# Token stack of state-space, attention and gated feed-forward layers with normalization

A Trainium2 kernel in raw Bass, and a series of changes to it. Each change is traced through the code, then its result is given.

The kernel runs a stack of phases over 1024 tokens: a state-space scan, grouped attention, and two gated feed-forward layers, each followed by `finish_phase`. `finish_phase` walks eight tiles of 128 tokens; in projecting calls the tensor engine accumulates a tile into `ps_y[s]`, with `s` alternating between two PSUM banks. The vector engine takes mean and variance into columns of `small`, gpsimd raises the variance to the power -0.5, and the normalized tile is added to `M.x`. Unless the call stores its output, the new `M.x` tile is normalized again, transposed into `ps_t[s]` and split into `M.xh` and `M.xl`. In `finish_phase` every engine runs its own unrolled sequence of steps, ordered against the others by counting semaphores, most of which rise once per tile.

## The inputs

The reference program's inputs, by name, type and shape:

~~~text
L0_attn_hidden_states: float32 [4, 256, 512]
L0_attn_W_in: float32 [2048, 512]
L0_attn_conv_w: float32 [1024, 4]
L0_attn_conv_b: float32 [1024]
L0_attn_W_x: float32 [64, 1024]
L0_attn_W_dt: float32 [1024, 32]
L0_attn_b_dt: float32 [1024]
L0_attn_A_log: float32 [1024, 16]
L0_attn_D: float32 [1024]
L0_attn_W_out: float32 [512, 1024]
L0_ffn_gate_w: int32 [1376, 512]
L0_ffn_gate_s: float32 [1376]
L0_ffn_up_w: int32 [1376, 512]
L0_ffn_up_s: float32 [1376]
L0_ffn_down_w: int32 [512, 1376]
L0_ffn_down_s: float32 [512]
L1_attn_Wq: float32 [4096, 512]
L1_attn_Wkr: float32 [512, 512]
L1_attn_Wdk: float32 [512, 512]
L1_attn_Wupk: float32 [512, 512]
L1_attn_Wupv: float32 [1024, 512]
L1_attn_Wo: float32 [512, 4096]
L1_ffn_w1: float32 [1792, 512]
L1_ffn_mean_w1: float32 [1792, 512]
L1_ffn_w2: float32 [512, 1792]
L1_ffn_mean_w2: float32 [512, 1792]
L1_ffn_w3: float32 [1792, 512]
L1_ffn_mean_w3: float32 [1792, 512]
~~~

## The kernel

This version passes the check below. Parts that the changes do not touch are left out, as marked.

~~~python
import numpy as np
import concourse.bass as bass
from concourse import mybir
F32 = mybir.dt.float32
F32R = mybir.dt.float32r
I32 = mybir.dt.int32
ALU = mybir.AluOpType
ACT = mybir.ActivationFunctionType
AX_X = mybir.AxisListType.X
P = 128
BATCH, SEQ, DM = 4, 256, 512
TOK = BATCH * SEQ
TT = TOK // P
KM = DM // P
HALF = 512
D_IN, N_ST, K_CONV, RANK = 1024, 16, 4, 32
KI = D_IN // P
NX = RANK + 2 * N_ST
F0 = 11
F1 = 14
FF0, FF1 = 1376, 1792
HEADS, GROUPS, HD = 32, 8, 128
HPG = HEADS // GROUPS
QT = SEQ // P
ROPE_HALF = 32
RMS_EPS, LN_EPS = 1e-6, 1e-5
N_DIFF = FF1 * DM
DIFF_COLS = N_DIFF // P
NEG = -1.0e30
C_ID, C_COS, C_SIN = 0, P, P + SEQ
C_COSK, C_SINK, C_MASK, C_END = P + 2 * SEQ, P + 3 * SEQ, P + 4 * SEQ, 2 * P + 4 * SEQ
V_CW = 0
V_CB = V_CW + KI * K_CONV
V_BDT = V_CB + KI
V_AL = V_BDT + KI
V_D = V_AL + BATCH * KI * N_ST
V_END = V_D + BATCH * KI
N_SUMS = 8
KB = 1024
class Places:
    def __init__(self, nc, tag, start, end):
        self.nc, self.tag, self.at, self.end = nc, tag, start, end
    def __call__(self, name, shape, dt=F32):
        size = int(np.prod(shape[1:])) * 4
        t = self.nc.alloc_sbuf_tensor_at(f"{self.tag}_{name}", list(shape), dt, offset=self.at)
        self.at += (size + 31) // 32 * 32
        assert self.at <= self.end, (self.tag, name, self.at - self.end)
        return t
class Stretches:
    def __init__(self, nc, *stretches):
        self.places = [Places(nc, f"stretch{i}", a, b) for i, (a, b) in enumerate(stretches)]
    def __call__(self, name, shape, dt=F32):
        size = int(np.prod(shape[1:])) * 4
        for p in self.places:
            if p.at + size <= p.end:
                return p(name, shape, dt)
        raise ValueError(f"no room for {name}")
class Signals:
    def __init__(self, nc):
        self.nc, self.held = nc, []
    def __call__(self, name):
        self.held.append(self.nc.alloc_semaphore(name))
        return self.held[-1]
    def close(self):
        self.nc.clear_and_free_semaphores(self.held)
        self.nc.all_engine_barrier()
def at_least(eng, sem, value):
    if isinstance(value, int) and value <= 0:
        return
    eng.wait_ge(sem, value)
def paired_steps(eng, n, step, head=3, tail=0):
    pairs = (n - max(2, tail) - head) // 2
    for i in range(head):
        step(i, i % 2)
    if pairs > 0:
        with eng.Fori(0, pairs) as j:
            step(j * 2 + head, 1)
            step(j * 2 + head + 1, 0)
    for i in range(head + 2 * max(pairs, 0), n):
        step(i, i % 2)
def exists(i, n):
    return not isinstance(i, int) or 0 <= i < n
def f32(ap):
    return ap.bitcast(F32)
def by_batch(ap):
    return ap.rearrange("p (b t) -> p b t", b=BATCH)
def cols(i, width):
    return bass.ds(i * width, width)
def load_inputs(nc, M, x_in, consts):
    signals = Signals(nc)
    loaded = signals("inputs_loaded")
    made = signals("small_consts_made")
    with nc.Block() as block:
        @block.sync
        def _(sp):
            xv = x_in.rearrange("(t p) c -> p t c", p=P)
            sp.dma_start(M.x[:, 0:1, :], xv[:, 0:1, :]).then_inc(loaded, 16)
            sp.wait_ge(loaded, 32)
        @block.scalar
        def _(act):
            act.dma_start(M.const[:, 0:P], consts[:, 0:P]).then_inc(loaded, 16)
        @block.gpsimd
        def _(pool):
            nc.gpsimd.memset(M.half[:, :], -0.5).then_inc(made, 1)
            nc.gpsimd.memset(M.ones[:, :], 1.0).then_inc(made, 1)
            pool.wait_ge(made, 2)
    signals.close()
def finish_phase(nc, tag, M, place, K, hidden=None, gate=None, w_raw=None, acc=None,
                 out_scale=None, last_out=None, norm_only=False, ahead=(), x_loads=()):
    signals = Signals(nc)
    sem = lambda n: signals(f"{tag}_{n}")
    proj = hidden is not None
    split_w, split_wl = sem("w_hi"), sem("w_lo")
    gated, h_hi, h_lo = sem("hidden_gated"), sem("hidden_hi"), sem("hidden_lo")
    y_ready, scaled = sem("y_ready"), sem("y_scaled")
    y_stats, y_moments, y_var, y_rstd, y_normed = (sem("y_stats"), sem("y_moments"), sem("y_var"),
                                                   sem("y_rstd"), sem("y_normed"))
    x_new, x_stats, x_moments, x_var, x_rstd, xn_ready = (sem("x_new"), sem("x_stats"), sem("x_moments"),
                                                          sem("x_var"), sem("x_rstd"), sem("xn_ready"))
    ahead_in, x_in = sem("ahead_in"), [sem(f"x_in{i}") for i in range(len(x_loads))]
    transposed, x_hi, x_lo, stored = sem("transposed"), sem("x_hi"), sem("x_lo"), sem("stored")
    if proj:
        wh = place("wh", [P, K, DM], F32R)
        wl = place("wl", [P, K, DM], F32R)
        hh = [place(f"hh{i}", [P, K, P], F32R) for i in range(2)]
        hl = [place(f"hl{i}", [P, K, P], F32R) for i in range(2)]
        hg = [place(f"hg{i}", [P, K, P]) for i in range(2)] if gate is not None else None
    small = place("small", [P, 2, 32])
    tmp = place("tmp", [P, DM])
    xn = [place(f"xn{i}", [P, DM]) for i in range(2)]
    ident = M.const[:, C_ID:C_ID + P]
    ps_y = [M.ps[:, i, :] for i in range(2)]
    ps_t = [M.ps[:, 2 + i, :] for i in range(2)]
    store = last_out is not None
    lag = 1 if norm_only else 2
    def y_of(t, s):
        if not proj:
            return acc[:, bass.ds(t, 1), :].rearrange("p a c -> p (a c)")
        return tmp[:, :] if out_scale is not None else ps_y[s]
    def x_of(t):
        return M.x[:, t, :]
    with nc.Block() as block:
        @block.sync
        def _(sp):
            for i, (_, dst, src) in enumerate(x_loads):
                sp.dma_start(dst, src).then_inc(x_in[i], 16)
            for dst, src in ahead:
                sp.dma_start(dst, src).then_inc(ahead_in, 16)
            for t in range(TT if store else 0):
                sp.wait_ge(x_new, t + 1)
                sp.dma_start(last_out[t * P:(t + 1) * P, :], M.x[:, t, :]).then_inc(stored, 16)
            if store:
                sp.wait_ge(stored, 16 * TT)
            if ahead:
                sp.wait_ge(ahead_in, 16 * len(ahead))
        @block.tensor
        def _(pe):
            def transposes(t, s):
                at_least(pe, xn_ready, t + 1)
                at_least(pe, x_lo, t - 1)
                for c in range(KM):
                    mm = nc.tensor.transpose(ps_t[s][:, c * P:(c + 1) * P], xn[s][:, c * P:(c + 1) * P], ident)
                mm.then_inc(transposed, 1)
            def step(t, s):
                if proj and t < TT:
                    at_least(pe, h_hi, t + 1)
                    at_least(pe, h_lo, t + 1)
                    at_least(pe, scaled if out_scale is not None else y_normed, t - 1)
                    for k in range(K):
                        if isinstance(t, int) and t == 0:
                            pe.wait_ge(split_w, k + 1)
                            pe.wait_ge(split_wl, k + 1)
                        nc.tensor.matmul(ps_y[s], hh[s][:, k, :], wh[:, k, :], start=(k == 0), stop=False)
                        nc.tensor.matmul(ps_y[s], hh[s][:, k, :], wl[:, k, :], start=False, stop=False)
                        mm = nc.tensor.matmul(ps_y[s], hl[s][:, k, :], wh[:, k, :], start=False, stop=(k == K - 1))
                    mm.then_inc(y_ready, 1)
                if not store and t >= lag:
                    transposes(t - lag, (t - lag) % 2)
            for t in range(TT + (0 if store else lag)):
                step(t, t % 2)
        @block.scalar
        def _(act):
            def hidden_hi(t, s):
                at_least(act, y_ready, t - 1)
                src = hidden(t, s)
                if gate is not None:
                    at_least(act, gated, t + 1)
                    src = hg[s][:, :, :]
                nc.scalar.activation(hh[s][:, :, :], src, ACT.Copy).then_inc(h_hi, 1)
            def x_high(t, s):
                at_least(act, transposed, t + 1)
                nc.scalar.activation(M.xh[:, :, cols(t, P)], ps_t[s].rearrange("p (c q) -> p c q", c=KM), ACT.Copy).then_inc(x_hi, 1)
            def step(t, s):
                if proj and t + 1 < TT:
                    hidden_hi(t + 1, 1 - s)
                if not store and t > lag:
                    x_high(t - lag - 1, (t - lag - 1) % 2)
            if proj:
                hidden_hi(0, 0)
                for k in range(K):
                    nc.scalar.activation(wh[:, k, :], w_raw[:, k, :], ACT.Copy).then_inc(split_w, 1)
            for t in range(TT + (0 if store else lag + 1)):
                step(t, t % 2)
        @block.gpsimd
        def _(pool):
            def gating(t, s):
                if gate is not None and t < TT:
                    at_least(pool, h_lo, t - 1)
                    nc.gpsimd.tensor_tensor(hg[s][:, :, :], hidden(t, s), gate(t, s),
                                            ALU.mult).then_inc(gated, 1)
            def hidden_low(t, s):
                src = hidden(t, s) if gate is None else hg[s][:, :, :]
                at_least(pool, y_ready, t - 1)
                at_least(pool, h_hi, t + 1)
                nc.gpsimd.tensor_tensor(hl[s][:, :, :], src, f32(hh[s][:, :, :]), ALU.subtract).then_inc(h_lo, 1)
            def rstd(var, done, out, t, s, col):
                at_least(pool, var, t + 1)
                nc.gpsimd.tensor_tensor(small[:, s, out:out + 1], small[:, s, col:col + 1], M.half[:, :],
                                        ALU.pow).then_inc(done, 1)
            to_new = 0 if proj or norm_only else 1
            def step(t, s):
                if not norm_only and t < TT:
                    rstd(y_var, y_rstd, 9, t, s, 8)
                if proj and t + 2 < TT:
                    hidden_low(t + 2, s)
                if not store and 0 <= t - to_new < TT:
                    rstd(x_var, x_rstd, 25, t - to_new, (t - to_new) % 2, 24)
                if proj:
                    gating(t + 3, 1 - s)
            if proj:
                gating(0, 0)
                gating(1, 1)
                hidden_low(0, 0)
                hidden_low(1, 1)
                gating(2, 0)
            for t in range(TT + to_new):
                step(t, t % 2)
        @block.vector
        def _(dve):
            def x_norm(t, s):
                at_least(dve, x_rstd, t + 1)
                at_least(dve, transposed, t - 1)
                nc.vector.tensor_scalar(xn[s][:, :], x_of(t), small[:, s, 22:23], small[:, s, 25:26],
                                        ALU.subtract, ALU.mult).then_inc(xn_ready, 1)
            def x_low(t, s):
                dve.wait_ge(x_hi, t + 1)
                nc.vector.tensor_tensor(M.xl[:, :, cols(t, P)], ps_t[s].rearrange("p (c q) -> p c q", c=KM),
                                        f32(M.xh[:, :, cols(t, P)]), ALU.subtract).then_inc(x_lo, 1)
            def y_moments_of(t, s):
                if proj:
                    at_least(dve, y_ready, t + 1)
                y = y_of(t, s)
                if out_scale is not None:
                    at_least(dve, x_new, t)
                    nc.vector.tensor_tensor(y, ps_y[s], out_scale[:, :], ALU.mult).then_inc(scaled, 1)
                    at_least(dve, scaled, t + 1)
                nc.vector.bn_stats(small[:, s, 0:6], y).then_inc(y_stats, 1)
                at_least(dve, y_stats, t + 1)
                nc.vector.bn_aggr(small[:, s, 6:8], small[:, s, 0:6]).then_inc(y_moments, 1)
                at_least(dve, y_moments, t + 1)
                nc.vector.tensor_scalar(small[:, s, 8:9], small[:, s, 7:8], LN_EPS, None, ALU.add).then_inc(y_var, 1)
            def residual(t, s):
                at_least(dve, y_rstd, t + 1)
                at_least(dve, x_new, t)
                nc.vector.tensor_scalar(tmp[:, :], y_of(t, s), small[:, s, 6:7], small[:, s, 9:10],
                                        ALU.subtract, ALU.mult).then_inc(y_normed, 1)
                at_least(dve, y_normed, t + 1)
                nc.vector.tensor_tensor(x_of(t), x_of(t), tmp[:, :], ALU.add).then_inc(x_new, 1)
            def x_moments_of(t, s):
                if not norm_only:
                    at_least(dve, x_new, t + 1)
                for i, (first, _, _) in enumerate(x_loads):
                    if first == t:
                        dve.wait_ge(x_in[i], 16)
                nc.vector.bn_stats(small[:, s, 16:22], x_of(t)).then_inc(x_stats, 1)
                at_least(dve, x_stats, t + 1)
                at_least(dve, xn_ready, t - 1)
                nc.vector.bn_aggr(small[:, s, 22:24], small[:, s, 16:22]).then_inc(x_moments, 1)
                at_least(dve, x_moments, t + 1)
                nc.vector.tensor_scalar(small[:, s, 24:25], small[:, s, 23:24], LN_EPS, None, ALU.add).then_inc(x_var, 1)
            to_new = 0 if proj or norm_only else 1
            to_norm, to_low = to_new + 1, lag + 1
            def step(t):
                if not norm_only and t < TT:
                    y_moments_of(t, t % 2)
                if not (store or norm_only) and 0 <= t - to_norm < TT:
                    x_norm(t - to_norm, (t - to_norm) % 2)
                if 0 <= t - to_new < TT:
                    if not norm_only:
                        residual(t - to_new, (t - to_new) % 2)
                    if not store:
                        x_moments_of(t - to_new, (t - to_new) % 2)
                if norm_only and 0 <= t - to_norm < TT:
                    x_norm(t - to_norm, (t - to_norm) % 2)
                if not store and 0 <= t - to_low < TT:
                    x_low(t - to_low, (t - to_low) % 2)
            if proj:
                for k in range(K):
                    dve.wait_ge(split_w, k + 1)
                    nc.vector.tensor_tensor(wl[:, k, :], w_raw[:, k, :], f32(wh[:, k, :]), ALU.subtract).then_inc(split_wl, 1)
            for t in range(TT + max(to_norm, to_low)):
                step(t)
    signals.close()
def widen_phase(nc, tag, M, place, F, kind, raw_dram, base_dram=None, hidden=None,
                x_conv=None, gate=None, scales=None, coeff=None, second=None, diff=None, raw=None, base=None, ahead=()):
    signals = Signals(nc)
    sem = lambda n: signals(f"{tag}_{n}")
    raw_in, ahead_in = [sem("raw_in0"), sem("raw_in1")], sem("ahead_in")
    w_diff, w_sign, w_full, w_hi, w_lo = (sem("w_diff"), sem("w_sign"), sem("w_full"),
                                                  sem("w_hi"), sem("w_lo"))
    prod, first_done, second_done = sem("products"), sem("first_done"), sem("second_done")
    tap = sem("tap")
    d_in, d_sub, d_abs = [sem("diff_in0"), sem("diff_in1")], sem("diff_sub"), sem("diff_abs")
    WC = 2 * KM * P
    RC = WC + DM if kind == "diff" else WC
    wh = [place(f"wh{i}", [P, 2, KM, P], F32R) for i in range(2)]
    wl = [place(f"wl{i}", [P, 2, KM, P], F32R) for i in range(2)]
    mid = [place(f"mid{i}", [P, TOK]) for i in range(2 if kind != "diff" else 1)]
    if kind == "diff":
        full = [place(f"full{i}", [P, RC]) for i in range(2)]
    if diff is not None:
        DC = DIFF_COLS // N_SUMS
        dw = [place(f"dw{i}", [P, 3, DC]) for i in range(2)]
        dm = [place(f"dm{i}", [P, 3, DC]) for i in range(2)]
        tail = F - N_SUMS + 1
    else:
        tail = 0
    flat = lambda t: t[:, :, :, :].rearrange("p a k o -> p (a k o)")
    ps = [[M.ps[:, 4 * s + 2 * a:4 * s + 2 * a + 2, :].rearrange("p a c -> p (a c)") for a in range(2)] for s in range(2)]
    with nc.Block() as block:
        @block.sync
        def _(sp):
            def step(f, s):
                at_least(sp, w_full if kind == "diff" else w_lo, f - 1)
                if not (isinstance(f, int) and f < 2):
                    sp.dma_start(raw[s][:, :], raw_dram[:, cols(f, RC)]).then_inc(raw_in[s], 16)
                    if kind == "diff":
                        sp.dma_start(base[s][:, :], base_dram[:, cols(f, RC)]).then_inc(raw_in[s], 16)
                if diff is not None and exists(f, N_SUMS):
                    at_least(sp, d_abs, f * 3 - 3)
                    for a, (w, m) in enumerate(diff["pairs"]):
                        sp.dma_start(dw[s][:, a, :], w[:, cols(f, DC)]).then_inc(d_in[s], 16)
                        sp.dma_start(dm[s][:, a, :], m[:, cols(f, DC)]).then_inc(d_in[s], 16)
            paired_steps(sp, F, step, tail=tail)
            for dst, src in ahead:
                sp.dma_start(dst, src).then_inc(ahead_in, 16)
            if ahead:
                sp.wait_ge(ahead_in, 16 * len(ahead))
            if diff is not None:
                sp.wait_ge(d_abs, 3 * N_SUMS)
        @block.tensor
        def _(pe):
            def step(f, s):
                at_least(pe, w_hi, f + 1)
                at_least(pe, w_lo, f + 1)
                at_least(pe, first_done, f - 1)
                at_least(pe, second_done, f - 1)
                for a in range(2):
                    for k in range(KM):
                        for w, x in ((wh, M.xh), (wh, M.xl), (wl, M.xh)):
                            for h in range(2):
                                mm = nc.tensor.matmul(ps[s][a][:, h * HALF:(h + 1) * HALF], w[s][:, a, k, :],
                                                      x[:, k, h * HALF:(h + 1) * HALF],
                                                      start=(k == 0 and w is wh and x is M.xh),
                                                      stop=(k == KM - 1 and w is wl))
                    mm.then_inc(prod, 1)
            paired_steps(pe, F, step)
        @block.scalar
        def _(act):
            def prepare(f, s):
                if kind == "diff":
                    at_least(act, w_diff, f + 1)
                    nc.scalar.activation(full[s][:, :], full[s][:, :], ACT.Sign).then_inc(w_sign, 1)
                    at_least(act, w_full, f + 1)
                    src = full[s][:, 0:WC]
                else:
                    at_least(act, raw_in[s], (f - s) * 8)
                    src = raw[s][:, 0:WC]
                at_least(act, prod, 2 * (f - 1))
                nc.scalar.activation(flat(wh[s]), src, ACT.Copy).then_inc(w_hi, 1)
            def differences(f, s):
                for a in range(3):
                    at_least(act, d_sub, 3 * f + a + 1)
                    nc.scalar.activation(dw[s][:, a, :], dw[s][:, a, :], ACT.Abs,
                                         accum_out=diff["sums"][:, a, bass.ds(f, 1)]).then_inc(d_abs, 1)
            def step(f, s):
                if exists(f + 1, F):
                    prepare(f + 1, 1 - s)
                if diff is not None and exists(f, N_SUMS):
                    differences(f, s)
                if kind == "ssm":
                    at_least(act, prod, 2 * f + 1)
                    at_least(act, first_done, f - 1)
                    nc.scalar.activation(mid[s][:, :], ps[s][0], ACT.Identity, bias=M.vec[:, bass.ds(f + V_CB, 1)],
                                         scale=M.vec[:, bass.ds(f * K_CONV + V_CW + K_CONV - 1, 1)]).then_inc(tap, 1)
                    at_least(act, prod, 2 * f + 2)
                    nc.scalar.activation(gate[:, :, cols(f, SEQ)], by_batch(ps[s][1]),
                                         ACT.Silu).then_inc(second_done, 1)
                    at_least(act, tap, 4 * f + 4)
                    nc.scalar.activation(x_conv[:, :, cols(f, SEQ)], by_batch(mid[s][:, :]),
                                         ACT.Silu).then_inc(first_done, 1)
                else:
                    m = mid[s % len(mid)]
                    at_least(act, prod, 2 * f + 1)
                    at_least(act, second_done, f - len(mid) + 1)
                    sc = scales[0][:, bass.ds(f, 1)] if kind == "int" else 1.0
                    nc.scalar.activation(m[:, :], ps[s][0], ACT.Silu, scale=sc).then_inc(first_done, 1)
            prepare(0, 0)
            paired_steps(act, F, step, tail=tail)
        @block.gpsimd
        def _(pool):
            def lows(f, s):
                if kind == "diff":
                    at_least(pool, w_full, f + 1)
                at_least(pool, w_hi, f + 1)
                src = full[s][:, 0:WC] if kind == "diff" else raw[s][:, 0:WC]
                nc.gpsimd.tensor_tensor(flat(wl[s]), src, f32(flat(wh[s])), ALU.subtract).then_inc(w_lo, 1)
            def difference(f, s):
                at_least(pool, raw_in[s], (f - s) * 16)
                at_least(pool, w_lo, f - 1)
                nc.gpsimd.tensor_tensor(full[s][:, :], raw[s][:, :], base[s][:, :], ALU.subtract).then_inc(w_diff, 1)
            def step(f, s):
                if kind != "int":
                    lows(f, s)
                if kind == "diff" and exists(f + 2, F):
                    difference(f + 2, s)
                if diff is not None and exists(f, N_SUMS):
                    at_least(pool, d_in[s], (f - s) * 48 + 96)
                    for a in range(3):
                        nc.gpsimd.tensor_tensor(dw[s][:, a, :], dw[s][:, a, :], dm[s][:, a, :], ALU.subtract).then_inc(d_sub, 1)
# ... lines 431 to 436 left out
        def _(dve):
            def int_lows(f, s):
                at_least(dve, w_hi, f + 1)
                nc.vector.tensor_tensor(flat(wl[s]), raw[s][:, :], f32(flat(wh[s])), ALU.subtract).then_inc(w_lo, 1)
            def whole(f, s):
                at_least(dve, w_sign, f + 1)
                for a, lo, hi in ((0, 0, WC // 2), (1, WC // 2, WC), (2, WC, RC)):
                    src = full[s][:, lo:hi]
                    dst = second[0][:, bass.ds(f, 1), :].rearrange("p a c -> p (a c)") if a == 2 else src
                    ins = nc.vector.scalar_tensor_tensor(dst, src, coeff[:, a:a + 1], base[s][:, lo:hi], ALU.mult, ALU.add)
                ins.then_inc(w_full, 1)
            def step(f, s):
                if kind == "int" and exists(f + 1, F):
                    int_lows(f + 1, 1 - s)
                if kind == "diff" and exists(f + 1, F):
                    whole(f + 1, 1 - s)
                if kind == "ssm":
                    m = mid[s][:, :].rearrange("p (b t) -> p b t", b=BATCH)
                    src = ps[s][0].rearrange("p (b t) -> p b t", b=BATCH)
                    for j in range(1, K_CONV):
                        at_least(dve, tap, 4 * f + j)
                        nc.vector.scalar_tensor_tensor(m[:, :, j:SEQ], src[:, :, 0:SEQ - j],
                                                       M.vec[:, bass.ds(f * K_CONV + V_CW + K_CONV - 1 - j, 1)],
                                                       m[:, :, j:SEQ], ALU.mult, ALU.add).then_inc(tap, 1)
                else:
                    at_least(dve, prod, 2 * f + 2)
                    at_least(dve, first_done, f + 1)
                    sc = scales[1][:, bass.ds(f, 1)] if kind == "int" else 1.0
                    nc.vector.scalar_tensor_tensor(hidden[:, bass.ds(f, 1), :].rearrange("p a c -> p (a c)"), ps[s][1],
                                                   sc, mid[s % len(mid)][:, :], ALU.mult, ALU.mult).then_inc(second_done, 1)
            if kind == "diff":
                whole(0, 0)
# ... lines 469 to 474 left out
def ssm_parameters(nc, M, place, x_conv, dt, bc_dram, wx, wdt, block_mean, bm, cm):
# ... lines 476 to 490 left out
    with nc.Block() as block:
# ... lines 492 to 502 left out
            def mean(h):
                pe.wait_ge(squared, h + 1)
                nc.tensor.matmul(ps_m[:, h * HALF:(h + 1) * HALF], block_mean[:, :],
                                 sq[:, h * HALF:(h + 1) * HALF], start=True, stop=True).then_inc(mean_ready, 1)
# ... lines 507 to 525 left out
        def _(act):
# ... lines 527 to 534 left out
            for f in range(KI):
                act.wait_ge(pre, f + 1)
                nc.scalar.activation(log1p[:, f * TOK:(f + 1) * TOK], ps_dt[f % 2], ACT.Abs,
                                     bias=M.vec[:, V_BDT + f:V_BDT + f + 1]).then_inc(magnitude, 1)
                act.wait_ge(magnitude, f + 1)
                nc.scalar.activation(log1p[:, f * TOK:(f + 1) * TOK], log1p[:, f * TOK:(f + 1) * TOK],
                                     ACT.Exp, scale=-1.0).then_inc(exped, 1)
            for f in range(KI):
                act.wait_ge(exped, f + 1)
                nc.scalar.activation(log1p[:, f * TOK:(f + 1) * TOK], log1p[:, f * TOK:(f + 1) * TOK],
                                     ACT.Ln, bias=1.0).then_inc(logged, 1)
        @block.vector
        def _(dve):
            nc.vector.memset(ssm[NX:P, :], 0.0).then_inc(pad_zero, 1)
            dve.wait_ge(a_exp, 1)
            nc.vector.tensor_scalar(M.vec[:, V_AL:V_D], M.vec[:, V_AL:V_D], -1.0, None, ALU.mult).then_inc(a_done, 1)
            for h in range(2):
                half = slice(h * HALF, (h + 1) * HALF)
                dve.wait_ge(mean_ready, h + 1)
                nc.vector.tensor_scalar(sq[:, half], ps_m[:, half], RMS_EPS, None, ALU.add).then_inc(eps_added, 1)
                dve.wait_ge(rooted, h + 1)
                nc.vector.reciprocal(sq[:, half], sq[:, half]).then_inc(inverse, 1)
                dve.wait_ge(inverse, h + 1)
                dve.wait_ge(kept, h + 1)
                nc.vector.tensor_tensor(ssm[0:NX, half], raw[:, half], sq[:, half], ALU.mult).then_inc(normed, 1)
            for f in range(KI):
                dve.wait_ge(magnitude, f + 1)
                bias = M.vec[:, V_BDT + f:V_BDT + f + 1]
                nc.vector.tensor_scalar(dt[:, :, f * SEQ:(f + 1) * SEQ], by_batch(ps_dt[f % 2]), bias, 0.0,
                                        ALU.add, ALU.max).then_inc(positive, 1)
            for f in range(KI):
                dve.wait_ge(logged, f + 1)
                dve.wait_ge(positive, f + 1)
                part = dt[:, :, f * SEQ:(f + 1) * SEQ]
                nc.vector.tensor_tensor(part, part, by_batch(log1p[:, f * TOK:(f + 1) * TOK]), ALU.add).then_inc(dt_done, 1)
    signals.close()
def scan_phase(nc, M, place, x_conv, dt, bc_dram, bm, cm, w_next, w_next_dram):
    signals = Signals(nc)
    sem = lambda n: signals(f"scan_{n}")
    NH, PIECES = N_ST // 2, 8
    NP = N_ST // PIECES
    W = NH * SEQ
    SLOTS = 4
# ... lines 578 to 590 left out
    def pairs(eng, body):
        body(0, 0)
        with eng.Fori(1, KI // 2) as j:
            body(0, j)
        with eng.Fori(1, BATCH) as b:
            with eng.Fori(0, KI // 2) as j:
                body(b, j)
    with nc.Block() as block:
# ... lines 599 to 614 left out
        def _(pool):
            pool.sem_inc(slots_free, SLOTS)
            def body(b, j):
                for r in range(2):
                    s = b * KI + j * 2 + r
                    at_least(pool, inflow_in, s * 2 - 2)
                    nc.gpsimd.tensor_tensor(u[r][:, :], flat_dt[:, cols(s, SEQ)], flat_x[:, cols(s, SEQ)],
                                            ALU.mult).then_inc(u_ready, 1)
                    pool.wait_ge(u_ready, s + 1)
                    for h in range(2):
                        at_least(pool, b_in[h], b * 16)
                        pool.wait_ge(slots_free, s * 2 + h + 1)
                        nc.gpsimd.tensor_tensor(slot[2 * r + h].rearrange("p (n t) -> p n t", n=NH),
                                                bm[:, h * NH:(h + 1) * NH, :],
                                                u[r][:, :].rearrange("p (a t) -> p a t", a=1).broadcast_to((P, NH, SEQ)),
                                                ALU.mult).then_inc(inflow_in, 1)
            pairs(pool, body)
        @block.scalar
        def _(act):
            act.wait_ge(heads_zero, 2)
            def finish(s, r):
                nc.scalar.activation(flat_x[:, cols(s, SEQ)], ps_y[r], ACT.Copy).then_inc(finished, 1)
            def body(b, j):
                for r in range(2):
                    s = b * KI + j * 2 + r
                    nc.scalar.activation(xd[r][:, :], flat_x[:, cols(s, SEQ)], ACT.Identity,
                                         scale=M.vec[:, bass.ds(s + V_D, 1)]).then_inc(skip_ready, 1)
                    for c in range(PIECES):
                        last = c == 4 and not (isinstance(s, int) and s == 0)
# ... lines 644 to 656 left out
        def _(dve):
            def part(r, c):
                return slot[2 * r + c // 4][:, (c % 4) * NP * SEQ:(c % 4 + 1) * NP * SEQ]
            def weigh(b, s, r, c):
                dve.wait_ge(scanned, s * PIECES + c + 1)
                if c % 4 == 0:
                    at_least(dve, c_in[c // 4], b * 16)
                nc.vector.tensor_tensor(part(r, c), state[c % 4], cm[:, c * NP:(c + 1) * NP, :].rearrange("p n t -> p (n t)"),
                                        ALU.mult).then_inc(weighted, 1)
            def body(b, j):
                for r in range(2):
                    s = b * KI + j * 2 + r
                    for c in range(PIECES):
# ... lines 670 to 672 left out
                        at_least(dve, weighted, s * PIECES + c - 3)
                        nc.vector.tensor_tensor_scan(state[c % 4], decay[c % 2], part(r, c), 0.0, ALU.mult, ALU.add).then_inc(scanned, 1)
                        if c > 0:
                            weigh(b, s, r, c - 1)
# ... lines 677 to 702 left out
def key_value_phase(nc, M, place, spare, raw, K, V, ch, cl, w_kv, w_v, wq_raw, wqh, wql, wq):
    signals = Signals(nc)
    sem = lambda n: signals(f"kv_{n}")
    R = ROPE_HALF
    NF, VC = 3 * KM, GROUPS * HD
    BUFS = 4
# ... lines 709 to 712 left out
    RING = 3
# ... lines 714 to 728 left out
    def weight(it):
        kind, i = items[it]
        if kind == "step":
            return raw[it % RING][:, 0:KM * P], wh[i % RING][:, :], wl[i % RING][:, :]
        return raw[it % RING][:, :], vwh[:, i, :], vwl[:, i, :]
    with nc.Block() as block:
# ... lines 735 to 793 left out
            def high(it):
                kind, i = items[it]
                at_least(act, raw_in[it % RING], it // RING * 16)
                if kind == "step":
                    at_least(act, prod, i - RING + 1)
                src, hi, _ = weight(it)
                nc.scalar.activation(hi, src, ACT.Copy).then_inc(w_hi, 1)
# ... lines 801 to 829 left out
        def _(pool):
            def low(it):
                pool.wait_ge(w_hi, it + 1)
                src, hi, lo = weight(it)
                nc.gpsimd.tensor_tensor(lo, src, f32(hi), ALU.subtract).then_inc(w_lo, 1)
            done = 0
            for f in range(NF):
# ... lines 837 to 839 left out
                if kinds[f] == "rotated":
                    j = (f - KM) // 2
                    pool.wait_ge(turned_done, 4 * j + 4)
                    nc.gpsimd.tensor_tensor(by_batch(turned[j % 2][:, :]), by_batch(turned[j % 2][:, :]), table(C_SINK),
                                            ALU.mult).then_inc(sine_done, 1)
            pool.wait_ge(q_hi, 1)
            nc.gpsimd.tensor_tensor(wql[:, :, :].rearrange("p k o -> p (k o)"), wq_raw[:, :],
                                    f32(wqh[:, :, :].rearrange("p k o -> p (k o)")), ALU.subtract).then_inc(q_lo, 1)
        @block.vector
        def _(dve):
            def add_turned(j):
                dve.wait_ge(cosine_done, j + 1)
                dve.wait_ge(sine_done, j + 1)
                for q in range(4):
                    rows, to = slice(q * R, (q + 1) * R), (q % 2) * 2 * R
                    nc.vector.tensor_tensor(K[to:to + R, 2 * j + q // 2, :], direct[j % 2][rows, :], turned[j % 2][rows, :],
                                            ALU.add).then_inc(rotated, 1)
            nc.vector.tensor_reduce(M.row_sums[:, :], M.diff_sums[:, :, :], AX_X, ALU.add).then_inc(rows, 1)
            dve.wait_ge(total, 1)
            nc.vector.tensor_scalar(M.coeff[:, :], M.ps[:, 7, 0:3], 1.0 / N_DIFF, None, ALU.mult).then_inc(coeff_done, 1)
            for f in range(NF):
                src = ps[f % BUFS]
# ... lines 862 to 864 left out
                elif kinds[f] == "rotated":
                    j = (f - KM) // 2
                    dve.wait_ge(turned_done, 4 * j + 4)
                    at_least(dve, rotated, 4 * (j - 1))
                    nc.vector.tensor_tensor(by_batch(direct[j % 2][:, :]), by_batch(src), table(C_COSK), ALU.mult).then_inc(cosine_done, 1)
                else:
                    j = (f - KM) // 2
# ... lines 872 to 877 left out
def attention_phase(nc, M, place, raw, wqh, wql, K, V, acc, wq, wo):
    signals = Signals(nc)
    sem = lambda n: signals(f"att_{n}")
    U = GROUPS * BATCH
    SCALE = float(HD) ** -0.5
# ... lines 883 to 890 left out
    QC = HPG * HD
# ... lines 892 to 903 left out
    X = [M.ps[:, 5 + i, :] for i in range(3)]
# ... lines 905 to 907 left out
    def groups(eng, body):
        for b in range(BATCH):
            body(0, b)
        with eng.Fori(1, GROUPS - 1) as g:
            for b in range(BATCH):
                body(g, b)
        for b in range(BATCH):
            body(GROUPS - 1, b)
    def more(g, b):
        return not (isinstance(g, int) and g == GROUPS - 1 and b == BATCH - 1)
    def after(g, b):
        return (g, b + 1) if b < BATCH - 1 else (g + 1, 0)
    with nc.Block() as block:
        @block.sync
        def _(sp):
            def load(g):
                if not isinstance(g, int):
                    sp.wait_ge(wo_lo, g)
                    sp.dma_start(raw[:, :], wq[:, cols(g, KM * QC)]).then_inc(raw_in, 16)
                at_least(sp, wq_lo, g)
                sp.dma_start(raw[:, :], wo[:, cols(g, HPG * DM)]).then_inc(raw_in, 16)
            load(0)
            with sp.Fori(1, GROUPS) as g:
                load(g)
# ... lines 932 to 1004 left out
            def turn(g, b):
                v = g * BATCH + b
                act.wait_ge(q_prod, v + 1)
                at_least(act, q_done, v)
                nc.scalar.activation(turned[0:64, :], ps_q[64:128, :], ACT.Copy)
                nc.scalar.activation(turned[64:128, :], ps_q[0:64, :], ACT.Copy).then_inc(q_turned, 1)
# ... lines 1011 to 1022 left out
            def query_weights(g):
                at_least(act, raw_in, g * 32)
                at_least(act, q_prod, g * BATCH)
                nc.scalar.activation(flat(wqh), raw[:, :], ACT.Copy).then_inc(wq_hi, 1)
            def output_weights(g):
                act.wait_ge(raw_in, g * 32 + 16)
                at_least(act, o_prod, g * BATCH * QT)
                nc.scalar.activation(flat(woh), raw[:, :], ACT.Copy).then_inc(wo_hi, 1)
# ... lines 1031 to 1053 left out
        def _(pool):
            def sine(g, b):
                v = g * BATCH + b
                pool.wait_ge(q_turned, v + 1)
                nc.gpsimd.tensor_tensor(heads(turned[:, :]), heads(turned[:, :]), over_heads(C_SIN, SEQ), ALU.mult).then_inc(q_sine, 1)
            def query_weights(g):
                pool.wait_ge(wq_hi, g)
                nc.gpsimd.tensor_tensor(flat(wql), raw[:, :], f32(flat(wqh)), ALU.subtract).then_inc(wq_lo, 1)
            def output_weights(g):
                pool.wait_ge(wo_hi, g + 1)
                nc.gpsimd.tensor_tensor(flat(wol), raw[:, :], f32(flat(woh)), ALU.subtract).then_inc(wo_lo, 1)
            def body(g, b):
                if more(g, b):
                    sine(*after(g, b))
                if b == 2 and not (isinstance(g, int) and g == GROUPS - 1):
                    query_weights(g + 1)
                if b == 0:
                    output_weights(g)
# ... lines 1072 to 1074 left out
        def _(dve):
            def cosine(g, b):
                v = g * BATCH + b
                dve.wait_ge(q_turned, v + 1)
                nc.vector.tensor_tensor(heads(direct[:, :]), heads(ps_q), over_heads(C_COS, SEQ), ALU.mult).then_inc(q_cosine, 1)
            def rotate(g, b):
                v = g * BATCH + b
                dve.wait_ge(q_cosine, v + 1)
                dve.wait_ge(q_sine, v + 1)
                at_least(dve, scored, v)
                nc.vector.tensor_tensor(flat(q), direct[:, :], turned[:, :], ALU.add).then_inc(q_done, 1)
            def maxima(g, b):
                v = g * BATCH + b
                dve.wait_ge(scored, v + 1)
                nc.vector.tensor_tensor(s0, s0, over_heads(C_MASK, P), ALU.add).then_inc(masked, 1)
                nc.vector.tensor_tensor(s1[:, :, P:SEQ], s1[:, :, P:SEQ], over_heads(C_MASK, P), ALU.add).then_inc(masked, 1)
                dve.wait_ge(masked, v * 2 + 2)
                at_least(dve, exped, v)
                nc.vector.tensor_reduce(mx[:, 0:4], s0, AX_X, ALU.max).then_inc(maxed, 1)
                nc.vector.tensor_reduce(mx[:, 4:8], s1, AX_X, ALU.max).then_inc(maxed, 1)
                dve.wait_ge(maxed, v * 2 + 2)
                nc.vector.tensor_scalar(nm[:, :], mx[:, :], -SCALE, None, ALU.mult).then_inc(neg_max, 1)
            def probabilities(g, b):
                v = g * BATCH + b
# ... lines 1099 to 1107 left out
            def accumulate(v, b):
                for t in range(QT):
                    dve.wait_ge(o_prod, v * QT + t + 1)
                    nc.vector.tensor_tensor(acc[:, QT * b + t, :], X[t], acc[:, QT * b + t, :], ALU.add).then_inc(added, 1)
            def body(g, b):
                v = g * BATCH + b
# ... lines 1114 to 1138 left out
def program(nc, D, out, stop_after=None, taps=None):
    M = type("Memory", (), {})()
    M.ps = nc.alloc_psum_tensor("psum", [P, 8, HALF], F32)
# ... lines 1142 to 1177 left out
    RC = (2 * KM * P + DM)
# ... lines 1179 to 1181 left out
    def step_weights(buffers, dram, width):
        return [(b[:, 0:width], dram[:, i * width:(i + 1) * width]) for i, b in enumerate(buffers)]
# ... lines 1184 to 1217 left out
    K, V = att("k", [P, GROUPS, TOK]), att("v", [P, TT, GROUPS * HD])
# ... lines 1219 to 1253 left out
def stationary(w, tiles=None):
    o, i = w.shape
    return w.reshape(o // P, P, i // P, P).transpose(3, 0, 2, 1)
def rows_padded(w, n):
    return np.concatenate([w, np.zeros((n - w.shape[0],) + w.shape[1:], w.dtype)])
def contraction_major(w):
    o, i = w.shape
    return np.ascontiguousarray(w.T.reshape(i // P, P, o).transpose(1, 0, 2))
def lay_out(a):
# ... lines 1263 to 1265 left out
    L = {"x": a["L0_attn_hidden_states"].reshape(TOK, DM), "const": c, "block_mean": m}
# ... lines 1267 to 1293 left out
def kernel(**inputs):
# ... lines 1295 to 1298 left out
    D = {n: nc.dram_tensor(f"in_{n}", v.shape, mybir.dt.from_np(v.dtype), kind="ExternalInput").ap() for n, v in arrays.items()}
    D["bc"] = nc.dram_tensor("bc_rows", (BATCH, 2 * N_ST, SEQ), F32).ap()
    out = nc.dram_tensor("out", (TOK, DM), F32, kind="ExternalOutput").ap()
# ... lines 1302 to 1305 left out
~~~

## The check

Each version is built for the chip and then run in the instruction-level simulator with its race detector on. The run must end, and the outputs must be finite and agree with the reference within bounds. A version can fail by a data race (a PSUM bank conflict among them), a semaphore race, a deadlock, NaN or inf, wrong values, a read of memory that it has not written, or a refusal by the build. The simulator fills memory that was never written with NaN and refuses most reads of bytes that still belong to an earlier tile.

## Change 1, to the kernel above

~~~diff
--- before.py
+++ after.py
@@ -136,7 +136,7 @@
     def y_of(t, s):
         if not proj:
             return acc[:, bass.ds(t, 1), :].rearrange("p a c -> p (a c)")
-        return tmp[:, :] if out_scale is not None else ps_y[s]
+        return ps_y[s]
     def x_of(t):
         return M.x[:, t, :]
     with nc.Block() as block:
~~~

The change makes `y_of` return `ps_y[s]` in every projecting call, so the product with `out_scale` is written back into PSUM instead of into `tmp`. Two things are to be checked: whether `bn_stats` and `residual` read `ps_y[s]` only after `scaled` has counted its tile, and whether the tensor engine's wait on `scaled` holds its next matmuls into `ps_y[s]` until the last read of that bank.

With `out_scale`, the vector engine issues `nc.vector.tensor_tensor(y, ps_y[s], out_scale[:, :], ALU.mult).then_inc(scaled, 1)` and passes `at_least(dve, scaled, t + 1)` before `bn_stats`. `residual` stands later on the same queue, behind `at_least(dve, y_rstd, t + 1)`, a count that descends from those statistics. Both read the finished product.

Tiles 0 and 2 share `ps_y[0]`, one 2 KiB bank. For t = 2 the tensor engine waits for `h_hi` 3, `h_lo` 3 and `scaled` 1. The third `h_lo` comes from `hidden_low(2, 0)`, which gpsimd issues behind its wait for `y_var` 1, so `bn_stats` of tile 0 is over.

The `tensor_scalar` in `residual(0, 0)` now also reads `ps_y[0]`. It raises `y_normed`, which the tensor engine does not consult in such a call, and the transposes of tile 0 follow these matmuls. The first matmul of tile 2, with `start=True`, can therefore write the bank during that read. The Trainium skill's PSUM page calls this a collision that the hardware does not arbitrate.

Verdict: it fails with a data race.

Result: the version failed with a data race.

~~~text
PsumBankConflict: PSUM bank conflict (core 0): PE WRITE(psum) and the earlier DVE READ(psum) both use PSUM bank 0, partitions 0-31, and nothing orders them: the earlier instruction is DVE instruction #728 and engine PE is only synchronized with DVE instructions through #727. Two engines may not access one 2048-byte PSUM bank within the same 32-partition quadrant at the same time, reads included and whether or not their bytes overlap (here partitions 0-127 on DVE and 0-127 on PE): the bank is one single-ported RAM per partition and the hardware does not arbitrate. On trn2 the NEFF runs to completion and NRT reports TRAINIUM_NC_ERROR_TYPE_PSUM_COLLISION (NRT_EXEC_COMPLETED_WITH_ERR, code 1004), a colliding read can return corrupted data and a colliding Activation or DVE write is mostly dropped; measured for every pairing of a PE write, an Activation read or write and a DVE read or write in one block, clean across quadrants and across banks. Order the two with a semaphore wait, or put them on different banks. (neuron-cc's scheduler fences such pairs, in a pass concourse does not run; Tile serializes the accesses to each PSUM bank.)
[cut]
~~~

## Change 2, to the kernel above

This one passes the check and is taken as given; a later change starts from it.

~~~diff
--- before.py
+++ after.py
@@ -115,6 +115,7 @@
     y_ready, scaled = sem("y_ready"), sem("y_scaled")
     y_stats, y_moments, y_var, y_rstd, y_normed = (sem("y_stats"), sem("y_moments"), sem("y_var"),
                                                    sem("y_rstd"), sem("y_normed"))
+    y_shift, x_shift = sem("y_shift"), sem("x_shift")
     x_new, x_stats, x_moments, x_var, x_rstd, xn_ready = (sem("x_new"), sem("x_stats"), sem("x_moments"),
                                                           sem("x_var"), sem("x_rstd"), sem("xn_ready"))
     ahead_in, x_in = sem("ahead_in"), [sem(f"x_in{i}") for i in range(len(x_loads))]
@@ -136,7 +137,7 @@
     def y_of(t, s):
         if not proj:
             return acc[:, bass.ds(t, 1), :].rearrange("p a c -> p (a c)")
-        return tmp[:, :] if out_scale is not None else ps_y[s]
+        return ps_y[s]
     def x_of(t):
         return M.x[:, t, :]
     with nc.Block() as block:
@@ -165,7 +166,7 @@
                 if proj and t < TT:
                     at_least(pe, h_hi, t + 1)
                     at_least(pe, h_lo, t + 1)
-                    at_least(pe, scaled if out_scale is not None else y_normed, t - 1)
+                    at_least(pe, x_new, t - 1)
                     for k in range(K):
                         if isinstance(t, int) and t == 0:
                             pe.wait_ge(split_w, k + 1)
@@ -251,7 +252,6 @@
                     at_least(dve, y_ready, t + 1)
                 y = y_of(t, s)
                 if out_scale is not None:
-                    at_least(dve, x_new, t)
                     nc.vector.tensor_tensor(y, ps_y[s], out_scale[:, :], ALU.mult).then_inc(scaled, 1)
                     at_least(dve, scaled, t + 1)
                 nc.vector.bn_stats(small[:, s, 0:6], y).then_inc(y_stats, 1)
@@ -259,6 +259,19 @@
                 nc.vector.bn_aggr(small[:, s, 6:8], small[:, s, 0:6]).then_inc(y_moments, 1)
                 at_least(dve, y_moments, t + 1)
                 nc.vector.tensor_scalar(small[:, s, 8:9], small[:, s, 7:8], LN_EPS, None, ALU.add).then_inc(y_var, 1)
+            def y_shift_of(t, s):
+                at_least(dve, y_rstd, t + 1)
+                at_least(dve, y_normed, t - 1)
+                nc.vector.tensor_scalar(small[:, s, 10:11], small[:, s, 6:7], -1.0, small[:, s, 9:10],
+                                        ALU.mult, ALU.mult).then_inc(y_shift, 1)
+            def x_shift_of(t, s):
+                at_least(dve, x_rstd, t + 1)
+                at_least(dve, xn_ready, t - 1)
+                nc.vector.tensor_scalar(small[:, s, 26:27], small[:, s, 22:23], -1.0, small[:, s, 25:26],
+                                        ALU.mult, ALU.mult).then_inc(x_shift, 1)
+            def add_y(t, s):
+                at_least(dve, y_normed, t + 1)
+                nc.vector.tensor_tensor(x_of(t), ps_y[s], x_of(t), ALU.add).then_inc(x_new, 1)
             def residual(t, s):
                 at_least(dve, y_rstd, t + 1)
                 at_least(dve, x_new, t)
@@ -280,6 +293,18 @@
                 nc.vector.tensor_scalar(small[:, s, 24:25], small[:, s, 23:24], LN_EPS, None, ALU.add).then_inc(x_var, 1)
             to_new = 0 if proj or norm_only else 1
             to_norm, to_low = to_new + 1, lag + 1
+            def step_proj(t):
+                if t < TT:
+                    y_moments_of(t, t % 2)
+                if not store and 0 <= t - to_low < TT:
+                    x_low(t - to_low, (t - to_low) % 2)
+                if not store and 0 <= t - 1 < TT:
+                    x_shift_of(t - 1, (t - 1) % 2)
+                if t < TT:
+                    y_shift_of(t, t % 2)
+                    add_y(t, t % 2)
+                    if not store:
+                        x_moments_of(t, t % 2)
             def step(t):
                 if not norm_only and t < TT:
                     y_moments_of(t, t % 2)
~~~

## Change 3, on top of change 2

~~~diff
--- before.py
+++ after.py
@@ -191,11 +191,24 @@
             def x_high(t, s):
                 at_least(act, transposed, t + 1)
                 nc.scalar.activation(M.xh[:, :, cols(t, P)], ps_t[s].rearrange("p (c q) -> p c q", c=KM), ACT.Copy).then_inc(x_hi, 1)
+            def y_norm(t, s):
+                act.wait_ge(y_shift, t + 1)
+                nc.scalar.activation(ps_y[s], ps_y[s], ACT.Identity, scale=small[:, s, 9:10],
+                                     bias=small[:, s, 10:11]).then_inc(y_normed, 1)
+            def x_norm(t, s):
+                act.wait_ge(x_shift, t + 1)
+                at_least(act, transposed, t - 1)
+                nc.scalar.activation(xn[s][:, :], x_of(t), ACT.Identity, scale=small[:, s, 25:26],
+                                     bias=small[:, s, 26:27]).then_inc(xn_ready, 1)
             def step(t, s):
                 if proj and t + 1 < TT:
                     hidden_hi(t + 1, 1 - s)
                 if not store and t > lag:
                     x_high(t - lag - 1, (t - lag - 1) % 2)
+                if proj and not store and 0 <= t - 1 < TT:
+                    x_norm(t - 1, 1 - s)
+                if proj and t < TT:
+                    y_norm(t, s)
             if proj:
                 hidden_hi(0, 0)
                 for k in range(K):
@@ -324,7 +337,10 @@
                     dve.wait_ge(split_w, k + 1)
                     nc.vector.tensor_tensor(wl[:, k, :], w_raw[:, k, :], f32(wh[:, k, :]), ALU.subtract).then_inc(split_wl, 1)
             for t in range(TT + max(to_norm, to_low)):
-                step(t)
+                if proj:
+                    step_proj(t)
+                else:
+                    step(t)
     signals.close()
 def widen_phase(nc, tag, M, place, F, kind, raw_dram, base_dram=None, hidden=None,
                 x_conv=None, gate=None, scales=None, coeff=None, second=None, diff=None, raw=None, base=None, ahead=()):
~~~

The change moves both normalizations of projecting calls to the scalar engine as `y_norm` and `x_norm`, and has the vector engine run `step_proj`. Two things are to be checked: whether the orders of `step_proj` and the scalar, gpsimd and tensor steps leave no cycle of waits, and whether each column of `small` keeps its value until `y_norm` or `x_norm` has read it.

Scalar step t runs `hidden_hi(t + 1, 1 - s)`, then `x_high` of t - 3, `x_norm` of t - 1, `y_norm` of t. `step_proj(t)` runs `x_low` of t - 3, `x_shift_of` of t - 1, `y_shift_of`, `add_y` in matching order after `y_moments_of`. The transposes of t - 3 belong to tensor step t - 1. gpsimd raises `y_rstd` t + 1 before `hidden_low(t + 2, s)`, whose `h_hi` heads scalar step t + 1, behind `y_norm(t, s)`. `rstd` for `x_var` comes next and feeds `x_shift_of` one vector step later. The matmuls of t + 1 need `x_new` t, from `add_y` of t - 1. Every wait points to earlier work.

Column 9 is rewritten for tile t after `y_var` t + 1. The vector engine raises that count behind `add_y` of t - 2, which waited for `y_normed` t - 1, so `y_norm` has read it. Column 10 has its own `at_least(dve, y_normed, t - 1)`. Column 25 follows `x_var` t + 1, behind `at_least(dve, xn_ready, t - 1)`. Column 26 has that same wait in `x_shift_of`.

Verdict: it passes the check.

Result: the version passed the check.

## Change 4, on top of change 3

~~~diff
--- before.py
+++ after.py
@@ -137,7 +137,7 @@
     def y_of(t, s):
         if not proj:
             return acc[:, bass.ds(t, 1), :].rearrange("p a c -> p (a c)")
-        return ps_y[s]
+        return tmp[:, :] if out_scale is not None else ps_y[s]
     def x_of(t):
         return M.x[:, t, :]
     with nc.Block() as block:
~~~

The change makes `y_of` return `tmp` again when `out_scale` is given, so the scaled product and its statistics use `tmp`. Two things are to be checked: whether each write of `tmp` comes after the previous tile's `bn_stats` has read it, and whether `y_norm` and `add_y` work on the same values from which `small` got its mean and variance.

`tmp` is a single buffer for all tiles. The product of tile t is written in `y_moments_of(t, t % 2)`. During the previous tile, the vector engine issued `bn_stats` and passed `at_least(dve, y_stats, t + 1)` before `bn_aggr`, so that read of `tmp` had completed. Projecting calls run `step_proj`, which never calls `residual`, so nothing else reads `tmp`. The writes are ordered.

`bn_stats` takes its input from `y`, which is `tmp`, the product with `out_scale`. Columns 6 and 9 of `small` therefore hold the mean and reciprocal deviation of the scaled tile, and column 10 holds minus their product. `ps_y[s]` still holds the bare matmul sums, because the product no longer goes back there.

`y_norm` activates `ps_y[s]` in place with `scale=small[:, s, 9:10]` and `bias=small[:, s, 10:11]`, and `add_y` adds that bank to `x_of(t)`. The sum receives `(ps_y - mean) * rstd` where `(ps_y * out_scale - mean) * rstd` belongs. A column scaled by 0.01 would enter with its first term 100 times too large. All waits are met, and the wrong residual goes on into the output.

Verdict: it gives wrong values.

Result: the version gave wrong values.

~~~text
output 0 (4, 256, 512): relative error 6.623e+01 (under 2e-2 is asked for); farthest at (2, 8, 456): 765.9326171875 for 5.257071495056152
~~~

## Change 5, on top of change 3

~~~diff
--- before.py
+++ after.py
@@ -166,7 +166,7 @@
                 if proj and t < TT:
                     at_least(pe, h_hi, t + 1)
                     at_least(pe, h_lo, t + 1)
-                    at_least(pe, x_new, t - 1)
+                    at_least(pe, scaled if out_scale is not None else y_normed, t - 1)
                     for k in range(K):
                         if isinstance(t, int) and t == 0:
                             pe.wait_ge(split_w, k + 1)
~~~

The change makes the matmuls of tile `t` wait on `scaled` or `y_normed`, rather than on `x_new`, to reach `t - 1`. Two things are to be checked: whether `rstd` rewrites column 9 of `small` only after `y_norm` of tile `t - 2` has read it, and whether the new wait keeps the matmuls out of `ps_y[s]` until `y_norm` and `add_y` of tile `t - 2` have finished there.

gpsimd writes column 9 of slot `s` in `rstd(y_var, y_rstd, 9, t, s, 8)`, behind a wait for `y_var` t + 1. The vector engine raises that count in `y_moments_of(t, t % 2)`, which follows `add_y` of tile t - 2 on its queue. That `add_y` waited for `y_normed` t - 1, raised when `y_norm` of tile t - 2 completed. Column 9 has been read before it is rewritten.

Take a call without `out_scale` and t = 2, where tiles 0 and 2 share `ps_y[0]`. The matmuls wait for `y_normed` 1. `add_y(0, 0)` waits for the same count before `nc.vector.tensor_tensor(x_of(t), ps_y[s], x_of(t), ALU.add)` reads the bank, so one increment releases both engines.

No other wait separates them. `h_lo` 3 comes from `hidden_low(2, 0)`, behind `y_var` 1, `y_ready` 1 and `h_hi` 3. `h_hi` 3 needs `y_ready` 1, a third `gated` where there is a gate, and its turn behind `y_norm(0, 0)` on the scalar queue, none of which follows the add. The transposes of tile 0 follow these matmuls. With `out_scale`, `scaled` 1 comes earlier still and leaves the same add uncovered. A write and a read can then meet in one bank, which the Trainium skill's PSUM page lists as a collision.

Verdict: it fails with a data race.

Result: the version failed with a data race.

~~~text
PsumBankConflict: PSUM bank conflict (core 0): PE WRITE(psum) and the earlier DVE READ(psum) both use PSUM bank 0, partitions 0-31, and nothing orders them: the earlier instruction is DVE instruction #615 and engine PE is only synchronized with DVE instructions through #614. Two engines may not access one 2048-byte PSUM bank within the same 32-partition quadrant at the same time, reads included and whether or not their bytes overlap (here partitions 0-127 on DVE and 0-127 on PE): the bank is one single-ported RAM per partition and the hardware does not arbitrate. On trn2 the NEFF runs to completion and NRT reports TRAINIUM_NC_ERROR_TYPE_PSUM_COLLISION (NRT_EXEC_COMPLETED_WITH_ERR, code 1004), a colliding read can return corrupted data and a colliding Activation or DVE write is mostly dropped; measured for every pairing of a PE write, an Activation read or write and a DVE read or write in one block, clean across quadrants and across banks. Order the two with a semaphore wait, or put them on different banks. (neuron-cc's scheduler fences such pairs, in a pass concourse does not run; Tile serializes the accesses to each PSUM bank.)
[cut]
~~~
